# A change to a kernel

A Trainium2 kernel in raw Bass. Each change is traced through the code before it is run; then its result is given, and at the end why.

## The inputs

From the reference program:

~~~python
kernel_name = 'mk_xattn_seq_d1_seqx_r8_47dd1f'
~~~

The reference program's inputs, by name, type and shape:

~~~text
x: float32 [128, 64, 128]
ctx_1024: float32 [128, 64, 128]
L0_xattn_kW: float32 [3, 128, 128]
L0_xattn_kb: float32 [3, 128]
L0_xattn_vW: float32 [3, 128, 128]
L0_xattn_vb: float32 [3, 128]
L0_xattn_oW: float32 [3, 128, 128]
L0_xattn_ob: float32 [3, 128]
L0_xattn_gammas: float32 [3, 8, 1, 1]
L0_xattn_alphas: float32 [3, 8, 64, 2]
L0_xattn_ln1_g: float32 [3, 128]
L0_xattn_ln1_b: float32 [3, 128]
L0_xattn_w1: float32 [3, 512, 128]
L0_xattn_b1: float32 [3, 512]
L0_xattn_w2: float32 [3, 128, 512]
L0_xattn_b2: float32 [3, 128]
L0_xattn_ln2_g: float32 [3, 128]
L0_xattn_ln2_b: float32 [3, 128]
L0_xattn_gumbel_E: float32 [3, 8, 64, 2]
~~~

## The kernel

This version passes the check below. Parts that the changes do not touch are left out, as marked.

~~~python
from contextlib import ExitStack
import concourse.bass as bass
from concourse import mybir
ALU = mybir.AluOpType
ACT = mybir.ActivationFunctionType
AX_X = mybir.AxisListType.X
F32 = mybir.dt.float32
BF16 = mybir.dt.bfloat16
P = 128
B, S, D, H, DFF, L = 128, 64, 128, 8, 512, 3
DK = D // H
BT = P // S
TB = 4
GROUPS = B // (BT * TB)
TOK = TB * P
BB = BT * TB
HP = H // 2
VW = 2 * DK + 2
FC = DFF // P
STEPS = L * TB
NEG = -1e32
TINY = 1e-30
EPS_LN = 1e-5
EPS_LOG = 1e-5
TE_MIN = 1e-5
BMASK = (1, 1, 0)
SKEW = 2 * S
PARTS = 3
SCHEDULE = {
    1: [("acc", 0, -1, 0), ("acc", 0, -1, 1), ("acc", 0, -1, 2)], 2: [("ff2", 0, -1, 0)], 3: [("attT", 1, -1, 0)],
    4: [("var", 0, -1, 2)], 5: [("proj", 1, -1, 0)], 7: [("key", 1, 0, 0)],
    8: [("value", 0, 0, 0), ("value", 1, 0, 0)], 9: [("var", 1, -1, 1), ("attT", 2, -2, 0)], 10: [("proj", 2, -2, 0)],
    13: [("var", 2, -2, 1)], 16: [("key", 2, -1, 0)], 17: [("value", 2, -1, 0), ("ff1", 2, -2, 0)],
    19: [("acc", 2, -2, 0), ("ff1", 2, -2, 1)], 20: [("ff1", 2, -2, 2)], 21: [("ff1", 2, -2, 3)],
    22: [("acc", 2, -2, 1)], 23: [("acc", 2, -2, 2)], 24: [("ff2", 2, -2, 0)],
    25: [("attT", 0, 0, 0), ("var", 2, -2, 2)], 26: [("proj", 0, 0, 0)],
    28: [("var", 0, 0, 1)], 29: [("key", 0, 1, 0)], 32: [("ff1", 0, 0, 0)], 33: [("ff1", 0, 0, 1)],
    34: [("ff1", 0, 0, 2), ("ff1", 0, 0, 3)],
}
NORMED = ("proj", "ff2")
ORDER = [job for part in sorted(SCHEDULE) for job in SCHEDULE[part]]
JOB_BANKS = 3
def spread_banks():
    left, banks = [0] * JOB_BANKS, []
    for turn in range(2):
        banks = []
        for part in sorted(SCHEDULE):
            for kind, layer, c, chunk in SCHEDULE[part]:
                if kind == "ff2" or (kind == "acc" and chunk > 0):
                    banks.append(banks[ORDER.index(("acc", layer, c, 0))])
                    continue
                life = 1.5
                if kind in ("proj", "acc"):
                    which = 1 if kind == "proj" else 2
                    var = next(p for p, jobs in SCHEDULE.items() for j in jobs if j[:2] == ("var", layer) and j[3] == which)
                    life = (var - part) % (PARTS * STEPS) + 2.5
                banks.append(min(range(JOB_BANKS), key=lambda n: left[n]))
                left[banks[-1]] = turn * PARTS * STEPS + part + life + 0.01 * len(banks)
    return banks
BANK = spread_banks()
OLDEST = min(job[2] for job in ORDER)
FIRST_ROUND, LOOP_FROM, LOOP_TO, LAST_ROUND = -1, -OLDEST, GROUPS - 2, GROUPS - 1 - OLDEST
def exists(i, c):
    return not isinstance(i, int) or 0 <= i + c < GROUPS
def line(i, a, b):
    return i * a + b
def block_no(i, layer, c):
    if isinstance(i, int):
        k = i + c
        return 2 * min(k + 2, GROUPS) + k if layer == 2 else 2 * k + max(k - 1, 0) + layer
    return line(i, 3, 3 * c + (4 if layer == 2 else layer - 1))
def tile_no(i, layer, c, t):
    if isinstance(i, int):
        return TB * block_no(i, layer, c) + t
    return line(i, 3 * TB, TB * (3 * c + (4 if layer == 2 else layer - 1)) + t)
def ffn_no(i, layer, c):
    if isinstance(i, int):
        k = i + c
        return min(k + 2, GROUPS) + k if layer == 2 else k + max(k - 1, 0)
    return line(i, 2, 2 * c + (2 if layer == 2 else -1))
def norm_no(i, layer, c, which):
    norms = [(n, job) for n, job in enumerate(ORDER) if job[0] in NORMED]
    place, own = next((n, job[2]) for n, job in norms if job[:2] == (NORMED[which - 1], layer))
    i, past = i + (c - own), LOOP_FROM
    def before(last):
        return sum(exists(n, job[2]) and (n < last or j < place)
                   for n in range(FIRST_ROUND, last + 1) for j, job in norms)
    return before(i) if isinstance(i, int) else line(i, len(norms), before(past) - past * len(norms))
def job_count(i, kind, layer, c, chunk=0):
    if kind == "ff1":
        if isinstance(i, int):
            return FC * ffn_no(i, layer, c) + chunk + 1
        return line(i, 2 * FC, FC * (2 * c + (2 if layer == 2 else -1)) + chunk + 1)
    if kind in ("acc", "ff2"):
        return ffn_no(i, layer, c) + 1
    if kind == "var":
        return norm_no(i, layer, c, chunk) + 1
    return block_no(i, layer, c) + 1
def after(eng, sem, count):
    if not isinstance(count, int) or count > 0:
        eng.wait_ge(sem, count)
def jobs_in(part, late=0):
    past, part = divmod(part - late, PARTS * STEPS)
    return [(ORDER.index(j), j[0], j[1], j[2] + past, j[3]) for j in SCHEDULE.get(part, [])]
def at_step(r):
    d, r = divmod(r, STEPS)
    layer = r // TB
    return layer, d - (layer == 2), r % TB
def rounds(eng, step):
    for i in range(FIRST_ROUND, LOOP_FROM):
        for r in range(STEPS):
            step(i, r)
    with eng.Fori(LOOP_FROM, LOOP_TO) as i:
        for r in range(STEPS):
            step(i, r)
    for i in range(LOOP_TO, LAST_ROUND + 1):
        for r in range(STEPS):
            step(i, r)
def build(nc, x, ctx, kW, vW, oW, vectors, gammas, alphas, w1, b1, w2, gumbel, out):
    with ExitStack() as stack:
        def sb(name, shape, dt=F32):
            return stack.enter_context(nc.sbuf_tensor(name, shape, dt))
        def sem(name):
            return stack.enter_context(nc.semaphore(name))
        psS = [stack.enter_context(nc.psum_tensor(f"psS{n}", [P, TOK], F32)) for n in range(2)]
        psT = stack.enter_context(nc.psum_tensor("psT", [P, TOK], F32))
        psO = stack.enter_context(nc.psum_tensor("psO", [P, TOK], F32))
        psE = stack.enter_context(nc.psum_tensor("psE", [P, TOK], F32))
        psJ = [stack.enter_context(nc.psum_tensor(f"psJ{n}", [P, TOK], F32)) for n in range(JOB_BANKS)]
        identf = sb("identf", [P, P])
        twins = sb("twins", [P, P], BF16)
        mask_bias = sb("mask_bias", [P, L, H * S], BF16)
        causal_bias = sb("causal_bias", [P, 2, H * S], BF16)
        keep = sb("keep", [P, 2, H * S])
        decay = sb("decay", [P, L, H * S])
        kWT = sb("kWT", [P, L, D])
        vWT = sb("vWT", [P, L, D])
        oWT = sb("oWT", [P, L, D])
        w1T = sb("w1T", [P, 2, DFF])
        w2T = sb("w2T", [P, 2, FC, D])
        cols = sb("cols", [P, 8, L])
        HKB, VB, OB, G1, B1, BF2, G2, B2 = range(8)
        b1c = sb("b1c", [P, L, FC])
        small = sb("small", [P, 4])
        xT = sb("xT", [P, 2, TOK])
        x1T = sb("x1T", [P, TOK])
        xfT = sb("xfT", [P, TOK])
        yT = sb("yT", [P, TOK])
        kh = sb("kh", [P, L, TOK])
        kx = [sb(f"kx{n}", [P, HP, TOK]) for n in range(L)]
        vx = [sb(f"vx{n}", [P, BB, HP, VW]) for n in range(L)]
        E = [sb(f"E{n}", [P, H * S + 1]) for n in range(TB)]
        W = [sb(f"W{n}", [P, H * S]) for n in range(TB)]
        raw = [sb(f"raw{n}", [P, H * S]) for n in range(TB)]
        PT = [sb(f"PT{n}", [P, HP, P]) for n in range(2)]
        tree = [sb(f"tree{n}", [P, H, n]) for n in (32, 16, 8)]
        neg1 = sb("neg1", [P, TB, H])
# ... lines 158 to 182 left out
        skew = nc.dram_tensor("skew", [L * H, S * (SKEW + 1)], F32, kind="Internal").ap()
# ... lines 184 to 196 left out
        max1_done = sem("max1_done")
# ... lines 198 to 200 left out
        raw_done = sem("raw_done")
# ... lines 202 to 208 left out
        root_done = sem("root_done")
        te_done = sem("te_done")
        logits_done = sem("logits_done")
        max2_done = sem("max2_done")
        shift2_done = sem("shift2_done")
        logitsT_ready = sem("logitsT_ready")
        probs_done = sem("probs_done")
        weighted_ready = sem("weighted_ready")
        rden2_done = sem("rden2_done")
        att_done = sem("att_done")
        kinds = ("key", "value", "attT", "proj", "var", "ff1", "ff2")
        ready = {k: sem(f"{k}_ready") for k in kinds}
        done = {k: sem(f"{k}_done") for k in kinds}
        x_loaded = [sem(f"x_loaded{n}") for n in range(2)]
        kx_filled = [sem(f"kx_filled{n}") for n in range(L)]
        padded = sem("padded")
        scaled = sem("scaled")
        square_done = sem("square_done")
        rstd_done = sem("rstd_done")
        affine_done = sem("affine_done")
        stored = sem("stored")
        x_groups = (ctx, x)
        def first(i, c):
            return isinstance(i, int) and i + c == 0
        def per_head(ap):
            return ap.rearrange("p (h k) -> p h k", h=H)
        def over_keys(ap):
            return ap.unsqueeze(2).to_broadcast([P, H, S])
        def bank_free(eng, i, place):
            n, back = place, 0
            while not isinstance(i, int) or i + back >= FIRST_ROUND:
                n -= 1
                if n < 0:
                    n, back = len(ORDER) - 1, back - 1
                kind, layer, c, chunk = ORDER[n]
                if BANK[n] == BANK[place] and exists(i, c + back):
                    assert kind != "acc"
                    if kind in NORMED:
                        after(eng, scaled, norm_no(i, layer, c + back, 1 + NORMED.index(kind)) + 1)
                    else:
                        reads = BT * 2 if kind == "value" else 1
                        after(eng, done[kind], job_count(i, kind, layer, c + back, chunk) * reads)
                    return
        ffn = {0: 0, 2: 1}
        block = stack.enter_context(nc.Block())
        @block.sync
        def _(sp):
# ... lines 256 to 264 left out
            def step(i, r):
                for part in range(PARTS * r, PARTS * r + PARTS):
                    for _, kind, layer, c, _ in jobs_in(part, 1):
                        if kind == "proj" and layer < 2 and exists(i, c) and exists(i, c + 1):
                            sp.wait_ge(ready["proj"], job_count(i, "proj", layer, c))
                            sp.dma_start(xT[:, layer], x_groups[layer][i + (c + 1)]).then_inc(x_loaded[layer], 16)
                        if kind == "key" and exists(i, c):
                            sp.wait_ge(done["key"], job_count(i, "key", layer, c))
                            if first(i, c):
                                sp.wait_ge(layer_zeroed, layer + 1)
                            for h in range(H):
                                rows = slice(h * DK, (h + 1) * DK)
                                sp.dma_start(kx[layer][rows, h % HP, :], kh[rows, layer, :]).then_inc(kx_filled[layer], 16)
                    for _, kind, layer, c, which in jobs_in(part, 2):
                        if kind == "var" and (layer, which) == (2, 2) and exists(i, c):
                            sp.wait_ge(affine_done, line(i, 1, c + 1))
                            sp.dma_start(out[i + c], outT[:]).then_inc(stored, 16)
# ... lines 282 to 285 left out
        def _(pe):
            def transposes(dst, parts, sem_):
                for n, src in enumerate(parts):
                    last = nc.tensor.transpose(dst[:, n * P:(n + 1) * P], src, identf[:])
                last.then_inc(sem_, 1)
            def centred_transposes(dst, parts):
                for n, src in enumerate(parts):
                    last = nc.tensor.matmul(dst[:, n * P:(n + 1) * P], src, centre[:], start=True, stop=True)
                last.then_inc(wT_ready, 1)
            pe.wait_ge(setup_pool, CENTRE_DONE)
            pe.wait_ge(weights_loaded, WEIGHT_LOADS * 16)
            centred_transposes(psJ[2], [oWn[:, l, :] for l in range(L)])
            for n in range(2):
                centred_transposes(psJ[n], [w2n[:, n, c * P:(c + 1) * P] for c in range(FC)])
            def column(k, first_one, more=()):
                nc.tensor.matmul(psT[:, k], *first_one, start=True, stop=not more, skip_group_check=True)
                for n, (weights, at, vector) in enumerate(more):
                    nc.tensor.matmul(psT[:, at], weights, vector, start=False, stop=n == len(more) - 1, skip_group_check=True)
            column(slice(OB * L, OB * L + L), (centre[:], cols[:, OB, :]), [(centre[:], slice(OB * L + 2, OB * L + 3), cols[:, B1, 1:2])])
            column(slice(BF2 * L, BF2 * L + L), (centre[:], cols[:, BF2, :]),
                   [(centre[:], slice(BF2 * L + l, BF2 * L + l + 1), cols[:, B1, l:l + 1]) for l in (0, 2)])
            column(slice(0, L), (identf[:], cols[:, HKB, :]), [(kWT[:, 2], slice(2, 3), cols[:, B1, 1:2])])
            column(slice(L, 2 * L), (identf[:], cols[:, VB, :]), [(vWT[:, 2], slice(L + 2, L + 3), cols[:, B2, 0:1])])
            for n, l in enumerate((0, 2)):
                at = 8 * L + n * FC
                column(slice(at, at + FC), (identf[:], b1c[:, l, :]),
                       [(w1T[:, n, k * P:(k + 1) * P], slice(at + k, at + k + 1), cols[:, B1, l:l + 1]) for k in range(FC)])
            nc.tensor.matmul(psT[:, TOK - 1:TOK], identf[:], cols[:, HKB, 0:1], start=True, stop=True).then_inc(wT_ready, 1)
            pe.wait_ge(wT_done, WT_DONE)
            def over_batches(ap):
                return ap.unsqueeze(1).to_broadcast([S, BT, HP * S])
            def halves(x):
                return slice(x * S, (x + 1) * S), slice(x * HP * S, (x + 1) * HP * S)
            def scores(i, layer, c, t):
                if t % 2:
                    return
                n = tile_no(i, layer, c, t)
                after(pe, raw_done, n)
                if t == 0:
                    pe.wait_ge(done["key"], job_count(i, "key", layer, c))
                    pe.wait_ge(kx_filled[layer], line(i, 16 * H, 16 * H * (c + 1)))
                    if first(i, c):
                        pe.wait_ge(mask_ready, BT * (layer + 1))
                for x in range(2):
                    half, own = halves(x)
                    nc.tensor.matmul(psS[x][:], twins[half], over_batches(mask_bias[half, layer, own]),
                                     start=True, stop=False, skip_group_check=True)
                for j in range(BT):
                    for b in range(BT):
                        first_token = (t * BT + j * BT + b) * S
                        tok = slice(first_token, first_token + S)
                        for x in range(2):
                            half, _ = halves(x)
                            last = nc.tensor.matmul(psS[x][b * S:(b + 1) * S, j * HP * S:(j + 1) * HP * S], kh[half, layer, tok],
                                                    kx[layer][half, :, tok], start=False, stop=True, skip_group_check=True)
                            if (j, b) == (BT - 1, BT - 1):
                                last.then_inc(scores_ready, 1)
            def causal(i, layer, c, t):
                n = tile_no(i, layer, c, t)
                x = t % 2
                half, own = halves(x)
                pe.wait_ge(shift1_done, n + 1)
                nc.tensor.matmul(psS[x][:], twins[half], causal_bias[half, BMASK[layer]], start=False, stop=True,
                                 skip_group_check=True).then_inc(causal_ready, 1)
            def logitsT(i, layer, c, t):
                n = tile_no(i, layer, c, t)
                after(pe, probs_done, n)
                pe.wait_ge(shift2_done, n + 1)
                transposes(psT, [W[t][:, g * P:(g + 1) * P] for g in range(HP)], logitsT_ready)
            def weighted(i, layer, c, t):
                n = tile_no(i, layer, c, t)
                after(pe, att_done, n)
                if t == 0:
                    pe.wait_ge(done["value"], job_count(i, "value", layer, c) * BT * 2)
                pe.wait_ge(probs_done, n + 1)
                for g in range(HP):
                    for b in range(BT):
                        last = nc.tensor.matmul(psO[b * S:(b + 1) * S, g * VW:(g + 1) * VW],
                                                PT[t % 2][:, g, b * S:(b + 1) * S], vx[layer][:, (t // 2) * HP + (g // 2) * BT + b, (t % 2) * 2 + g % 2, :],
                                                start=True, stop=True)
                last.then_inc(weighted_ready, 1)
            def job(i, place, kind, layer, c, chunk):
                dst = psJ[BANK[place]]
                if kind != "ff2" and (kind != "acc" or chunk == 0):
                    bank_free(pe, i, place)
                count = lambda k, l=layer, cc=c: job_count(i, k, l, cc)
                if kind == "key":
                    if layer == 2:
                        pe.wait_ge(scaled, norm_no(i, 1, c, 1) + 1)
                        src = x1T[:]
                    else:
                        pe.wait_ge(x_loaded[layer], line(i, 16, 16 * (c + 1)))
                        src = xT[:, layer]
                    nc.tensor.matmul(dst[:], kWT[:, layer], src, start=True, stop=True).then_inc(ready[kind], 1)
                elif kind == "value":
                    if layer == 2:
                        pe.wait_ge(scaled, norm_no(i, 0, c, 2) + 1)
                        src = yT
                    else:
                        src = xT[:, layer]
                    for t in range(TB):
                        last = nc.tensor.matmul(dst[:, t * P:(t + 1) * P], src[:, t * P:(t + 1) * P], vWT[:, layer],
                                                start=True, stop=True)
                    last.then_inc(ready[kind], 1)
                elif kind == "attT":
                    pe.wait_ge(att_done, tile_no(i, layer, c, TB))
                    transposes(dst, [att[:, layer, t, :] for t in range(TB)], ready[kind])
                elif kind == "proj":
                    nc.tensor.matmul(dst[:], centre_g[:, 1] if layer == 2 else centre[:], x1T[:] if layer == 2 else xT[:, layer],
                                     start=True, stop=False)
                    pe.wait_ge(done["attT"], count("attT"))
                    if layer == 2:
                        pe.wait_ge(padded, line(i, 1, c + 1))
                    nc.tensor.matmul(dst[:], oWT[:, layer], attT[:], start=False, stop=True).then_inc(ready[kind], 1)
                elif kind == "var":
                    pe.wait_ge(square_done, job_count(i, kind, layer, c, chunk))
                    nc.tensor.matmul(dst[:], average[:], square[:], start=True, stop=True).then_inc(ready[kind], 1)
                elif kind == "ff1":
                    pe.wait_ge(scaled, norm_no(i, layer, c, 1) + 1)
                    nc.tensor.matmul(dst[:], w1T[:, ffn[layer], chunk * P:(chunk + 1) * P], xfT[:],
                                     start=True, stop=True).then_inc(ready[kind], 1)
                elif kind in ("acc", "ff2"):
                    if kind == "ff2":
                        chunk = FC - 1
                    if chunk == 0:
                        nc.tensor.matmul(dst[:], centre_g[:, layer], xfT[:], start=True, stop=False)
                    pe.wait_ge(done["ff1"], job_count(i, "ff1", layer, c, chunk))
                    last = nc.tensor.matmul(dst[:], w2T[:, ffn[layer], chunk, :], hT[:, chunk, :],
                                            start=False, stop=(kind == "ff2"))
                    if kind == "ff2":
                        last.then_inc(ready[kind], 1)
            def stage(i, r, lag, work):
                layer, c, t = at_step(r - lag)
                if exists(i, c):
                    work(i, layer, c, t)
            def jobs(i, part):
                for one in jobs_in(part):
                    if exists(i, one[3]):
                        job(i, *one)
            def step(i, r):
                jobs(i, PARTS * r)
                stage(i, r, 3, logitsT)
                jobs(i, PARTS * r + 1)
                stage(i, r, 0, causal)
                stage(i, r, -1, scores)
                jobs(i, PARTS * r + 2)
                stage(i, r, 3, weighted)
            rounds(pe, step)
        @block.scalar
        def _(act):
            tiny, eps_log, one, eps_ln = (small[:, n:n + 1] for n in range(4))
            nc.scalar.preload_act_table_set("natural_log_exp_and_others")
            act.wait_ge(setup_pool, 1)
            act.wait_ge(loaded, 32)
            nc.scalar.activation(ge[:].rearrange("p s c -> p (s c)"), ge[:].rearrange("p s c -> p (s c)"),
                                 ACT.Ln, bias=eps_log[0:L * H]).then_inc(setup_act, 1)
            act.wait_ge(setup_dve, MASK_ROWS)
            nc.scalar.dma_start(bass.AP(skew.tensor, 0, [[S * (SKEW + 1), L * H], [SKEW + 1, S], [1, SKEW]]),
                                hidden[:].unsqueeze(1).to_broadcast([L * H, S, SKEW])).then_inc(skew_written, 16)
            act.wait_ge(gammas_loaded, 16)
            nc.scalar.activation(gam[:, 1, :], gam[:, 0, :], ACT.Abs).then_inc(setup_act, 1)
            act.wait_ge(setup_act, 2)
            nc.scalar.activation(gam[:, 2, :], gam[:, 1, :], ACT.Exp, scale=-1.0).then_inc(setup_act, 1)
            act.wait_ge(setup_act, 3)
            nc.scalar.activation(gam[:, 3, :], gam[:, 2, :], ACT.Ln, bias=one).then_inc(setup_act, 1)
            act.wait_ge(skew_written, 16)
            for n in range(BT):
                nc.scalar.dma_start(shifted_mask[n * S:(n + 1) * S].rearrange("p l h k -> p (l h) k"),
                                    bass.AP(skew.tensor, S, [[SKEW, S], [S * (SKEW + 1), L * H], [1, S]])).then_inc(skew_read, 16)
            act.wait_ge(weights_loaded, WEIGHT_LOADS * 16)
            targets = [(oWT[:].rearrange("p l d -> p (l d)"), psJ[2][:, 0:L * D]),
                       (w2T[:, 0].rearrange("p c d -> p (c d)"), psJ[0][:]), (w2T[:, 1].rearrange("p c d -> p (c d)"), psJ[1][:])]
            for n, (dst, src) in enumerate(targets):
                act.wait_ge(wT_ready, n + 1)
                nc.scalar.copy(dst, src).then_inc(wT_done, 1)
            act.wait_ge(wT_ready, 4)
            nc.scalar.mul(cols[:, HKB, :], psT[:, 0:L], 0.5).then_inc(wT_done, 1)
            for dst, src in ((cols[:, VB, :], psT[:, L:2 * L]), (cols[:, OB, :], psT[:, OB * L:OB * L + L]),
                             (cols[:, BF2, :], psT[:, BF2 * L:BF2 * L + L]), (b1c[:, 0, :], psT[:, 8 * L:8 * L + FC]),
                             (b1c[:, 2, :], psT[:, 8 * L + FC:8 * L + 2 * FC])):
                nc.scalar.copy(dst, src).then_inc(wT_done, 1)
            for dst, src, n, l in ((kWT[:, 2], kWT[:, 2], G1, 1), (vWT[:, 2], vWT[:, 2], G2, 0), (w1T[:, 0], w1T[:, 0], G1, 0),
                                   (w1T[:, 1], w1T[:, 1], G1, 2), (centre_g[:, 0], centre[:], G1, 0),
                                   (centre_g[:, 1], centre[:], G1, 1), (centre_g[:, 2], centre[:], G1, 2)):
                nc.scalar.activation(dst, src, ACT.Copy, scale=cols[:, n, l:l + 1]).then_inc(wT_done, 1)
            act.wait_ge(wT_done, WT_DONE)
            def exp1(i, layer, c, t):
                n = tile_no(i, layer, c, t)
                act.wait_ge(shift1_done, n + 1)
                nc.scalar.activation(E[t][:, 0:H * S], E[t][:, 0:H * S], ACT.Exp).then_inc(exp1_done, 1)
            def keep_raw(i, layer, c, t):
                n = tile_no(i, layer, c, t)
                act.wait_ge(causal_ready, n + 1)
                after(act, logits_done, n + 1 - TB)
                nc.scalar.copy(raw[t][:], psS[t % 2][:]).then_inc(raw_done, 1)
            def logs(i, layer, c, t):
                n = tile_no(i, layer, c, t)
                act.wait_ge(dist_done, n + 1)
                nc.scalar.activation(W[t][:], W[t][:], ACT.Ln, bias=tiny).then_inc(log_done, 1)
            def roots(i, layer, c, t):
                n = tile_no(i, layer, c, t)
                act.wait_ge(log_done, n + 1)
                nc.scalar.activation(W[t][:], W[t][:], ACT.Exp, scale=0.5).then_inc(root_done, 1)
            def decays(i, layer, c, t):
                n = tile_no(i, layer, c, t)
                act.wait_ge(root_done, n + 1)
                after(act, logits_done, n)
                nc.scalar.activation(psE[:], W[t][:], ACT.Exp, scale=-1.0).then_inc(te_done, 1)
            def probs(i, layer, c, t):
                n = tile_no(i, layer, c, t)
                act.wait_ge(logitsT_ready, n + 1)
                after(act, weighted_ready, n + 1 - 2)
                nc.scalar.activation(PT[t % 2][:].rearrange("p g q -> p (g q)"), psT[:], ACT.Exp).then_inc(probs_done, 1)
            def job(i, place, kind, layer, c, chunk):
                src = psJ[BANK[place]]
                mine = job_count(i, kind, layer, c, chunk)
                column = lambda n: cols[:, n, layer:layer + 1]
                if kind == "acc":
                    return
                act.wait_ge(ready[kind], mine)
                if kind == "key":
                    after(act, scores_ready, tile_no(i, layer, c - 1, TB) if exists(i, c - 1) else 0)
                    nc.scalar.activation(kh[:, layer], src[:], ACT.Identity, scale=0.5, bias=column(HKB)).then_inc(done[kind], 1)
                elif kind == "value":
                    after(act, weighted_ready, tile_no(i, layer, c - 1, TB) if exists(i, c - 1) else 0)
                    if first(i, c):
                        act.wait_ge(layer_zeroed, layer + 1)
                    for b in range(BT):
                        for e in range(2):
                            nc.scalar.copy(
                                vx[layer][e * S:(e + 1) * S].rearrange("p (t b) g c -> p t b g c", b=BT)[:, :, b, :, e * (DK + 1):e * (DK + 1) + DK],
                                src[b * S:(b + 1) * S].rearrange("p (t g e d) -> p t g e d", t=TB, g=HP, e=2)[:, :, :, e, :]
                            ).then_inc(done[kind], 1)
                elif kind == "attT":
                    after(act, ready["proj"], mine - 1)
                    nc.scalar.activation(attT[:], src[:], ACT.Identity, bias=column(VB)).then_inc(done[kind], 1)
                    if layer == 2:
                        act.wait_ge(done[kind], mine)
                        if first(i, c):
                            act.wait_ge(setup_pool, KEEP_DONE)
                        nc.scalar.copy(attT[:].rearrange("p (b q) -> p b q", b=BB)[:, :, 0:1],
                                       zeros[:, 0:BB].unsqueeze(2)).then_inc(padded, 1)
                elif kind in NORMED:
                    n = norm_no(i, layer, c, 1 + NORMED.index(kind))
                    after(act, ready["var"], n)
                    nc.scalar.activation(square[:], src[:], ACT.Square,
                                         bias=column(OB if kind == "proj" else BF2)).then_inc(square_done, 1)
                elif kind == "var":
                    after(act, scaled, mine - 1)
                    nc.scalar.activation(rstd[:], src[:], ACT.Ln, bias=eps_ln).then_inc(done[kind], 1)
                elif kind == "ff1":
                    after(act, ready["ff2"], ffn_no(i, layer, c))
                    if first(i, c):
                        act.wait_ge(mask_ready, BT * L)
                    nc.scalar.activation(hT[:, chunk], src[:], ACT.Relu, bias=b1c[:, layer, chunk:chunk + 1]).then_inc(done[kind], 1)
            def inverse_deviation(i, layer, c, which):
                n = norm_no(i, layer, c, which)
                act.wait_ge(done["var"], n + 1)
                nc.scalar.activation(rstd[:], rstd[:], ACT.Exp, scale=-0.5).then_inc(rstd_done, 1)
            def stage(i, r, lag, work):
                layer, c, t = at_step(r - lag)
                if exists(i, c):
                    work(i, layer, c, t)
            def jobs(i, part):
                for one_job in jobs_in(part, 1):
                    if exists(i, one_job[3]):
                        job(i, *one_job)
            def norms(i, part):
                for _, kind, layer, c, which in jobs_in(part, 1):
                    if kind == "var" and exists(i, c):
                        inverse_deviation(i, layer, c, which)
            def step(i, r):
                stage(i, r, 2, roots)
                jobs(i, PARTS * r)
                stage(i, r, 2, decays)
                norms(i, PARTS * r)
                jobs(i, PARTS * r + 1)
                norms(i, PARTS * r + 1)
                stage(i, r, 3, probs)
                stage(i, r, 0, exp1)
                stage(i, r, 0, keep_raw)
                jobs(i, PARTS * r + 2)
                stage(i, r, 1, logs)
                norms(i, PARTS * r + 2)
            rounds(act, step)
        @block.vector
        def _(dve):
            count = [0]
            def setup(ins):
                count[0] += 1
                ins.then_inc(setup_dve, 1)
                dve.wait_ge(setup_dve, count[0])
            def zero(n):
                setup(nc.vector.memset(vx[n][:].rearrange("p b g c -> p (b g c)"), 0.0))
                for e in range(2):
                    setup(nc.vector.memset(vx[n][e * S:(e + 1) * S, :, :, e * (DK + 1) + DK:(e + 1) * (DK + 1)], 1.0))
                nc.vector.memset(kx[n][:].rearrange("p h t -> p (h t)"), 0.0).then_inc(layer_zeroed, 1)
            setup(nc.vector.memset(hidden[:, 0:S], 0.0))
            for t in range(TB):
                setup(nc.vector.memset(E[t][:, H * S:H * S + 1], 0.0))
            dve.wait_ge(setup_act, 1)
            setup(nc.vector.tensor_tensor(al[:], al[:], ge[:], ALU.subtract))
            setup(nc.vector.tensor_tensor(hidden[:, S:SKEW], al[:, :, 0], al[:, :, 1], ALU.is_ge))
            setup(nc.vector.tensor_scalar(hidden[:], hidden[:], NEG, None, ALU.mult))
            assert count[0] == MASK_ROWS, count[0]
            zero(0)
            dve.wait_ge(setup_act, 4)
            setup(nc.vector.scalar_tensor_tensor(gam[:, 4, :], gam[:, 0, :], 0.0, gam[:, 3, :], ALU.max, ALU.add))
            setup(nc.vector.tensor_tensor(gam[:, 4, :], gam[:, 4, :], gam[:, 4, :], ALU.mult))
            dve.wait_ge(setup_pool, CENTRE_DONE)
            for l in range(L):
                setup(nc.vector.tensor_tensor(per_head(decay[:, l]), per_head(dist_ij[:]),
                                              over_keys(gam[:, 4, l * H:(l + 1) * H]), ALU.mult))
            zero(1)
            dve.wait_ge(wT_done, WEIGHTS_DONE)
            zero(2)
            assert count[0] == SETUP_DVE, count[0]
            dve.wait_ge(setup_pool, KEEP_DONE)
            def over(n, k):
                return n * 3 + k
            def max1(i, layer, c, t):
                dve.wait_ge(scores_ready, tile_no(i, layer, c, t) + 1)
                nc.vector.tensor_reduce(neg1[:, t], per_head(psS[t % 2][:]), AX_X, ALU.max, negate=True).then_inc(max1_done, 1)
            def shift1(i, layer, c, t):
                n = tile_no(i, layer, c, t)
                dve.wait_ge(max1_done, n + 1)
                after(dve, tree_step, over(n - TB, 1))
                nc.vector.tensor_tensor(per_head(E[t][:, 0:H * S]), per_head(psS[t % 2][:]), over_keys(neg1[:, t]),
                                        ALU.add).then_inc(shift1_done, 1)
            def scan(i, layer, c, t):
                n = tile_no(i, layer, c, t)
                dve.wait_ge(exp1_done, n + 1)
                after(dve, logitsT_ready, n + 1 - TB)
                nc.vector.tensor_tensor_scan(W[t][:, ::-1], E[t][:, 1:H * S + 1][:, ::-1], keep[:, BMASK[layer]][:, ::-1],
                                             0.0, ALU.add, ALU.mult).then_inc(scan_done, 1)
            def den1_of(i, layer, c, t):
                dve.wait_ge(tree_step, over(tile_no(i, layer, c, t), 3))
                nc.vector.tensor_reduce(den1[:, t], tree[2][:], AX_X, ALU.add).then_inc(den1_done, 1)
            def rden1_of(i, layer, c, t):
                dve.wait_ge(den1_done, tile_no(i, layer, c, t) + 1)
                nc.vector.reciprocal(rden1[:, t], den1[:, t]).then_inc(rden1_done, 1)
            def logits(i, layer, c, t):
                n = tile_no(i, layer, c, t)
                dve.wait_ge(te_done, n + 1)
                dve.wait_ge(raw_done, n + 1)
                nc.vector.scalar_tensor_tensor(W[t][:], psE[:], TE_MIN, raw[t][:], ALU.max, ALU.mult).then_inc(logits_done, 1)
            def max2(i, layer, c, t):
                dve.wait_ge(logits_done, tile_no(i, layer, c, t) + 1)
                nc.vector.tensor_reduce(neg2[:, t], per_head(W[t][:]), AX_X, ALU.max, negate=True).then_inc(max2_done, 1)
            def shift2(i, layer, c, t):
                dve.wait_ge(max2_done, tile_no(i, layer, c, t) + 1)
                nc.vector.tensor_tensor(per_head(W[t][:]), per_head(W[t][:]), over_keys(neg2[:, t]), ALU.add).then_inc(shift2_done, 1)
            att_parts = psO[:, 0:HP * VW].rearrange("p (h c) -> p h c", h=H)
            def per_j(ap):
                return ap.rearrange("p (j h) d -> p j h d", j=BT)
            def rden2_of(i, layer, c, t):
                dve.wait_ge(weighted_ready, tile_no(i, layer, c, t) + 1)
                nc.vector.reciprocal(rden2[:, t].unsqueeze(2), att_parts[:, :, DK:DK + 1]).then_inc(rden2_done, 1)
            def attend(i, layer, c, t):
                dve.wait_ge(rden2_done, tile_no(i, layer, c, t) + 1)
                if t == 0:
                    after(dve, ready["attT"], job_count(i, "attT", layer, c - 1) if exists(i, c - 1) else 0)
                first_pair, own = t // 2 * 2, slice(t % 2 * D // 2, (t % 2 + 1) * D // 2)
                nc.vector.tensor_tensor(att[:, layer, first_pair:first_pair + BT, own].rearrange("p j (h d) -> p j h d", h=HP),
                                        per_j(att_parts[:, :, 0:DK]), per_j(rden2[:, t].unsqueeze(2).to_broadcast([P, H, DK])),
                                        ALU.mult).then_inc(att_done, 1)
            def scale(i, place, layer, c, which):
                n = norm_no(i, layer, c, which)
                centred = psJ[BANK[next(m for m, job in enumerate(ORDER) if job[:2] == (NORMED[which - 1], layer))]]
# ... lines 655 to 671 left out
                nc.vector.scalar_tensor_tensor(dst[:], centred[:], cols[:, bias, layer:layer + 1], rstd[:],
                                               ALU.add, ALU.mult).then_inc(scaled, 1)
            def stage(i, r, lag, *work):
                layer, c, t = at_step(r - lag)
                if exists(i, c):
                    for one in work:
                        one(i, layer, c, t)
            def affine(i, place, layer, c, which):
                if (layer, which) != (2, 2):
                    return
                dve.wait_ge(scaled, norm_no(i, layer, c, which) + 1)
                after(dve, stored, line(i, 16, 16 * c))
                nc.vector.tensor_scalar(outT[:], normed[:], cols[:, G2, 2:3], cols[:, B2, 2:3],
                                        ALU.mult, ALU.add).then_inc(affine_done, 1)
            def norms(i, part, late, work):
                for place, kind, layer, c, which in jobs_in(part, late):
                    if kind == "var" and exists(i, c):
                        work(i, place, layer, c, which)
            def step(i, r):
                stage(i, r, 1, scan)
                stage(i, r, 0, max1)
                stage(i, r, 1, den1_of)
                stage(i, r, 0, shift1)
                stage(i, r, 1, rden1_of)
                norms(i, PARTS * r, 2, scale)
                stage(i, r, 4, rden2_of)
                norms(i, PARTS * r + 1, 2, scale)
                norms(i, PARTS * r, 2, affine)
                norms(i, PARTS * r + 1, 2, affine)
                stage(i, r, 4, attend)
                stage(i, r, 2, logits)
                stage(i, r, 2, max2)
                stage(i, r, 2, shift2)
                norms(i, PARTS * r + 2, 2, scale)
                norms(i, PARTS * r + 2, 2, affine)
            rounds(dve, step)
        @block.gpsimd
        def _(pool):
            count = [0]
            def setup(ins):
                count[0] += 1
                ins.then_inc(setup_pool, 1)
                pool.wait_ge(setup_pool, count[0])
# ... lines 715 to 746 left out
            for l in range(L):
                for n in range(BT):
                    rows = slice(n * S, (n + 1) * S)
                    nc.gpsimd.affine_select(out=per_head(mask_bias[rows, l]), in_=shifted_mask[rows, l], compare_op=ALU.is_ge,
                                                  fill=0.0, base=-BMASK[l], pattern=[[0, H], [1, S]], channel_multiplier=-1).then_inc(mask_ready, 1)
                    pool.wait_ge(mask_ready, BT * l + n + 1)
            pool.wait_ge(setup_dve, SETUP_DVE)
            def sums(k):
                half = (32, 16, 8)[k]
                def work(i, layer, c, t):
                    n = tile_no(i, layer, c, t)
                    if k == 0:
                        pool.wait_ge(exp1_done, n + 1)
                    after(pool, tree_step, n * 3 + k)
                    if k == 2:
                        after(pool, den1_done, n)
                    src = per_head(E[t][:, 0:H * S]) if k == 0 else tree[k - 1][:]
                    nc.gpsimd.tensor_tensor(tree[k][:], src[:, :, 0:half], src[:, :, half:2 * half], ALU.add).then_inc(tree_step, 1)
                return work
            def decayed(i, layer, c, t):
                n = tile_no(i, layer, c, t)
                pool.wait_ge(scan_done, n + 1)
                own = decay[:, layer, t % 2 * HP * S:(t % 2 + 1) * HP * S].unsqueeze(1).to_broadcast([P, BT, HP * S])
                w = W[t][:].rearrange("p (j k) -> p j k", j=BT)
                nc.gpsimd.tensor_tensor(w, w, own, ALU.mult).then_inc(decay_done, 1)
            def distances(i, layer, c, t):
                n = tile_no(i, layer, c, t)
                pool.wait_ge(decay_done, n + 1)
                pool.wait_ge(rden1_done, n + 1)
                nc.gpsimd.tensor_tensor(per_head(W[t][:]), per_head(W[t][:]), over_keys(rden1[:, t]), ALU.mult).then_inc(dist_done, 1)
            def stage(i, r, lag, work):
                layer, c, t = at_step(r - lag)
                if exists(i, c):
                    work(i, layer, c, t)
            def step(i, r):
                stage(i, r, 2, distances)
                stage(i, r, 1, sums(0))
                stage(i, r, 1, sums(1))
                stage(i, r, 1, sums(2))
                stage(i, r, 1, decayed)
            rounds(pool, step)
WEIGHT_LOADS = 7
WEIGHTS_DONE = 3
WT_DONE = WEIGHTS_DONE + 6 + 7
MASK_ROWS = 1 + TB + 3
SETUP_DVE = MASK_ROWS + 2 + L + 3 * L
CENTRE_DONE = 6
KEEP_DONE = CENTRE_DONE + 3 + 8 + 2
_INS = ["x", "ctx_1024", "L0_xattn_kW", "L0_xattn_vW", "L0_xattn_oW", "vectors", "L0_xattn_gammas", "L0_xattn_alphas",
        "L0_xattn_w1", "L0_xattn_b1", "L0_xattn_w2", "L0_xattn_gumbel_E"]
_COLS = ["L0_xattn_kb", "L0_xattn_vb", "L0_xattn_ob", "L0_xattn_ln1_g", "L0_xattn_ln1_b", "L0_xattn_b2", "L0_xattn_ln2_g",
# ... lines 798 to 811 left out
def kernel(**inputs):
# ... lines 813 to 818 left out
    for name, a in laid_out(_np, inputs).items():
        arrays[f"in_{name}"] = a
        args.append(nc.dram_tensor(f"in_{name}", a.shape, _mybir.dt.from_np(a.dtype), kind="ExternalInput").ap())
    out = nc.dram_tensor("out_0", (GROUPS, D, TOK), F32, kind="ExternalOutput").ap()
# ... lines 823 to 826 left out
~~~

## The check

Each version is built for the chip and then run in the instruction-level simulator with its race detector on. The run must end, and the outputs must be finite and agree with the reference within bounds. A version can fail by a data race, a semaphore race, a deadlock, NaN or inf, wrong values, a read of memory that it has not written, or a refusal by the build. The simulator fills memory that was never written with NaN and refuses most reads of bytes that still belong to an earlier tile.

## Change 1, to the kernel above

~~~diff
--- before.py
+++ after.py
@@ -40,6 +40,7 @@
 NORMED = ("proj", "ff2")
 ORDER = [job for part in sorted(SCHEDULE) for job in SCHEDULE[part]]
 JOB_BANKS = 3
+S_BANKS = 3
 def spread_banks():
     left, banks = [0] * JOB_BANKS, []
     for turn in range(2):
@@ -122,10 +123,9 @@
             return stack.enter_context(nc.sbuf_tensor(name, shape, dt))
         def sem(name):
             return stack.enter_context(nc.semaphore(name))
-        psS = [stack.enter_context(nc.psum_tensor(f"psS{n}", [P, TOK], F32)) for n in range(2)]
+        psS = [stack.enter_context(nc.psum_tensor(f"psS{n}", [P, TOK], F32)) for n in range(S_BANKS)]
         psT = stack.enter_context(nc.psum_tensor("psT", [P, TOK], F32))
         psO = stack.enter_context(nc.psum_tensor("psO", [P, TOK], F32))
-        psE = stack.enter_context(nc.psum_tensor("psE", [P, TOK], F32))
         psJ = [stack.enter_context(nc.psum_tensor(f"psJ{n}", [P, TOK], F32)) for n in range(JOB_BANKS)]
         identf = sb("identf", [P, P])
         twins = sb("twins", [P, P], BF16)
@@ -227,6 +227,8 @@
         rstd_done = sem("rstd_done")
         affine_done = sem("affine_done")
         stored = sem("stored")
+        def bank(layer, t):
+            return psS[(layer * TB + t) % S_BANKS]
         x_groups = (ctx, x)
         def first(i, c):
             return isinstance(i, int) and i + c == 0
@@ -320,7 +322,7 @@
                 if t % 2:
                     return
                 n = tile_no(i, layer, c, t)
-                after(pe, raw_done, n)
+                after(pe, raw_done, n - 1)
                 if t == 0:
                     pe.wait_ge(done["key"], job_count(i, "key", layer, c))
                     pe.wait_ge(kx_filled[layer], line(i, 16 * H, 16 * H * (c + 1)))
@@ -328,7 +330,7 @@
                         pe.wait_ge(mask_ready, BT * (layer + 1))
                 for x in range(2):
                     half, own = halves(x)
-                    nc.tensor.matmul(psS[x][:], twins[half], over_batches(mask_bias[half, layer, own]),
+                    nc.tensor.matmul(bank(layer, t + x)[:], twins[half], over_batches(mask_bias[half, layer, own]),
                                      start=True, stop=False, skip_group_check=True)
                 for j in range(BT):
                     for b in range(BT):
@@ -336,7 +338,7 @@
                         tok = slice(first_token, first_token + S)
                         for x in range(2):
                             half, _ = halves(x)
-                            last = nc.tensor.matmul(psS[x][b * S:(b + 1) * S, j * HP * S:(j + 1) * HP * S], kh[half, layer, tok],
+                            last = nc.tensor.matmul(bank(layer, t + x)[b * S:(b + 1) * S, j * HP * S:(j + 1) * HP * S], kh[half, layer, tok],
                                                     kx[layer][half, :, tok], start=False, stop=True, skip_group_check=True)
                             if (j, b) == (BT - 1, BT - 1):
                                 last.then_inc(scores_ready, 1)
@@ -345,7 +347,7 @@
                 x = t % 2
                 half, own = halves(x)
                 pe.wait_ge(shift1_done, n + 1)
-                nc.tensor.matmul(psS[x][:], twins[half], causal_bias[half, BMASK[layer]], start=False, stop=True,
+                nc.tensor.matmul(bank(layer, t)[:], twins[half], causal_bias[half, BMASK[layer]], start=False, stop=True,
                                  skip_group_check=True).then_inc(causal_ready, 1)
             def logitsT(i, layer, c, t):
                 n = tile_no(i, layer, c, t)
@@ -426,8 +428,8 @@
                 jobs(i, PARTS * r)
                 stage(i, r, 3, logitsT)
                 jobs(i, PARTS * r + 1)
+                stage(i, r, -1, scores)
                 stage(i, r, 0, causal)
-                stage(i, r, -1, scores)
                 jobs(i, PARTS * r + 2)
                 stage(i, r, 3, weighted)
             rounds(pe, step)
@@ -477,7 +479,7 @@
                 n = tile_no(i, layer, c, t)
                 act.wait_ge(causal_ready, n + 1)
                 after(act, logits_done, n + 1 - TB)
-                nc.scalar.copy(raw[t][:], psS[t % 2][:]).then_inc(raw_done, 1)
+                nc.scalar.copy(raw[t][:], bank(layer, t)[:]).then_inc(raw_done, 1)
             def logs(i, layer, c, t):
                 n = tile_no(i, layer, c, t)
                 act.wait_ge(dist_done, n + 1)
@@ -489,8 +491,9 @@
             def decays(i, layer, c, t):
                 n = tile_no(i, layer, c, t)
                 act.wait_ge(root_done, n + 1)
+                after(act, probs_done, n)
                 after(act, logits_done, n)
-                nc.scalar.activation(psE[:], W[t][:], ACT.Exp, scale=-1.0).then_inc(te_done, 1)
+                nc.scalar.activation(psT[:], W[t][:], ACT.Exp, scale=-1.0).then_inc(te_done, 1)
             def probs(i, layer, c, t):
                 n = tile_no(i, layer, c, t)
                 act.wait_ge(logitsT_ready, n + 1)
@@ -556,14 +559,14 @@
                         inverse_deviation(i, layer, c, which)
             def step(i, r):
                 stage(i, r, 2, roots)
+                stage(i, r, 3, probs)
+                stage(i, r, 1, keep_raw)
                 jobs(i, PARTS * r)
                 stage(i, r, 2, decays)
                 norms(i, PARTS * r)
                 jobs(i, PARTS * r + 1)
                 norms(i, PARTS * r + 1)
-                stage(i, r, 3, probs)
                 stage(i, r, 0, exp1)
-                stage(i, r, 0, keep_raw)
                 jobs(i, PARTS * r + 2)
                 stage(i, r, 1, logs)
                 norms(i, PARTS * r + 2)
@@ -605,12 +608,12 @@
                 return n * 3 + k
             def max1(i, layer, c, t):
                 dve.wait_ge(scores_ready, tile_no(i, layer, c, t) + 1)
-                nc.vector.tensor_reduce(neg1[:, t], per_head(psS[t % 2][:]), AX_X, ALU.max, negate=True).then_inc(max1_done, 1)
+                nc.vector.tensor_reduce(neg1[:, t], per_head(bank(layer, t)[:]), AX_X, ALU.max, negate=True).then_inc(max1_done, 1)
             def shift1(i, layer, c, t):
                 n = tile_no(i, layer, c, t)
                 dve.wait_ge(max1_done, n + 1)
                 after(dve, tree_step, over(n - TB, 1))
-                nc.vector.tensor_tensor(per_head(E[t][:, 0:H * S]), per_head(psS[t % 2][:]), over_keys(neg1[:, t]),
+                nc.vector.tensor_tensor(per_head(E[t][:, 0:H * S]), per_head(bank(layer, t)[:]), over_keys(neg1[:, t]),
                                         ALU.add).then_inc(shift1_done, 1)
             def scan(i, layer, c, t):
                 n = tile_no(i, layer, c, t)
@@ -628,7 +631,7 @@
                 n = tile_no(i, layer, c, t)
                 dve.wait_ge(te_done, n + 1)
                 dve.wait_ge(raw_done, n + 1)
-                nc.vector.scalar_tensor_tensor(W[t][:], psE[:], TE_MIN, raw[t][:], ALU.max, ALU.mult).then_inc(logits_done, 1)
+                nc.vector.scalar_tensor_tensor(W[t][:], psT[:], TE_MIN, raw[t][:], ALU.max, ALU.mult).then_inc(logits_done, 1)
             def max2(i, layer, c, t):
                 dve.wait_ge(logits_done, tile_no(i, layer, c, t) + 1)
                 nc.vector.tensor_reduce(neg2[:, t], per_head(W[t][:]), AX_X, ALU.max, negate=True).then_inc(max2_done, 1)
~~~

### Trace

**Step 1. The hunks in order.**
- `S_BANKS = 3`. `psS` grows from 2 to 3 tensors and `psE` is dropped. `bank(layer, t)` picks `psS[(layer*4+t) % 3]`.
- `scores` waits `raw_done` for n-1 instead of n. Its writes go to `bank(layer, t + x)`.
- `causal`, `keep_raw`, `max1` and `shift1` use `bank(layer, t)`.
- PE step order: `scores` (lag -1) now precedes `causal` (lag 0).
- `decays` writes `psT` and gains `after(act, probs_done, n)`. `logits` reads `psT`.
- ACT step order: `probs` (lag 3) moves from after `jobs(3r+1)` to before `jobs(3r)`. `keep_raw` moves to lag 1, also before `jobs(3r)`.

**Step 2. PSUM space.** The total was 2+1+1+1+3 = 8 banks. It is now 3+1+1+3 = 8 banks, and each tensor is 512 fp32 = 2 KiB. It fits.

**Step 3. Does `scores` overwrite a live bank?** At odd step r it writes tiles r+1 and r+2, in banks (r+1)%3 and (r+2)%3. Tile r holds r%3, which differs from both. The wait is for `raw_done` r, so tiles up to r-1 are copied, and those include the earlier owners r-2 and r-1.
- First trip: tiles 0 and 1 take banks 0 and 1 with no wait. Tiles 2 and 3 take banks 2 and 0 after `raw_done` 1, when tile 0 has been copied.
- Twelve steps per round is 0 mod 3, so the rotation carries over between full rounds.
- Skipped layer 2, round 0: tile 7 has bank 1, and the next pair (tiles 8, 9) takes banks 0 and 1 with only `raw_done` 7. PE has by then run `logitsT` of tile 7 at step 10, behind `pe.wait_ge(shift2_done, n + 1)`. DVE reached that through `dve.wait_ge(raw_done, n + 1)`, so tile 7 was copied. The question closes there.

**Step 4. Accumulation bits in the rotated banks.** The mask matmul with `start=True` covers all 128 partitions and 512 columns, and later matmuls add to it. The Trainium skill's page on PSUM says that `first_mm` clears only its own bank. Scores for other tiles therefore cannot disturb tile r before `causal` adds to it.

**Step 5. Does sharing `psT` race?** `decays(n)` follows `probs_done` n, so the read of `psT` by `probs(n-1)` is over. `logits(n)` waits `te_done`. `logitsT(n)` waits `shift2_done` n+1, which DVE raises after `logits(n)`. All three hand-overs are ordered. ScalarE writes fp32 to PSUM and VectorE takes one PSUM tensor input, `psT`, so both operands are legal.

**Step 6. Can the ACT reorder block itself through the tile pipeline?** At ACT step r, `probs(r-3)` needs `logitsT(r-3)` from PE step r. That needs `shift2` from DVE step r-1, which needs `decays(r-3)` from ACT step r-1. That much is acyclic. `keep_raw(r-1)` needs `causal(r-1)` from PE step r-1, which is also fine. However, PE step r runs `jobs(i, PARTS * r)` before `logitsT`. Does any job of part 3r wait on an ACT job that now stands behind `probs`? ACT handles schedule part p at part p+1, so the critical case is a PE job at part 3r that needs the ACT reader of a part 3r-1 job.

**Step 7. Bank assignment by hand.** This follows `spread_banks` in turn 0 from left = [0,0,0].
- Part 1 acc: bank 0, life 3+2.5, left 6.51. Chunks 1 and 2 and `ff2` share it.
- Part 3 attT: bank 1, 4.55. Part 4 var: bank 2, 5.56.
- Part 5 proj: bank 1, life 4+2.5, 11.57.
- Part 7 key: bank 2, 8.58.
- Part 8 value layer 0: left [6.51, 11.57, 8.58], so bank 0, 9.59. Value layer 1: bank 2, 9.60.
- Part 9 `var(1,-1,1)`: left [9.59, 11.57, 9.60], so bank 0, 10.61. attT layer 2: bank 2.

Does the final turn agree? The rest of turn 0:
- part 10: bank 0, 15.63; part 13: bank 2, 14.64; part 16: bank 1, 17.65
- part 17: bank 2, 18.66 and bank 0, 18.67
- part 19: bank 1, 27.68 and bank 2, 20.69; part 20: bank 0, 21.70; part 21: bank 2, 22.71
- part 25: bank 0, 26.75 and bank 2, 26.76; part 26: bank 0, 30.77; part 28: bank 2, 29.78
- part 29: bank 1, 30.79; part 32: bank 2, 33.80; part 33: bank 0, 34.81
- part 34: bank 1, 35.82 and bank 2, 35.83

Turn 1 starts from [34.81, 35.82, 35.83]. It picks 0, 1, 2, 1, 2 and then value in banks 0 and 2, with left [45.59, 47.57, 45.60] before part 9. `var(1,-1,1)` again takes bank 0.

**Step 8. The wait of that var.** For its place, `bank_free` walks back. Value layer 1 has bank 2 and does not match. Value layer 0 has bank 0 and matches, giving `after(eng, done[kind], job_count(...) * reads)` with reads = 4. PE at step 3, in `jobs(i, 9)`, must therefore see the ACT copies of value layer 0 of the same round.

**Step 9. Real numbers in round i = 1.** In round 0 the var has i+c = -1 and does not exist, so nothing blocks there. In round 1 it exists (group 0).
- `block_no(1,0,0)` = 2, so the wait is `done["value"]` ≥ 3*4 = 12.
- Completed so far: layers 0 and 1 of group 0, which is 8. Value layer 2 in round 0 did not exist. The missing 4 come only from ACT's value job for layer 0 of group 1.
- That job is schedule part 8, `jobs_in(9, 1)`, so it runs in ACT step 3's `jobs(i, 9)`.
- ACT step 3 now runs `roots` and then `stage(i, r, 3, probs)` first. The tile is layer 0, c 0, t 0, with n = 4*2 = 8, so it waits for `logitsT_ready` ≥ 9.
- Eight tiles have been transposed so far. The ninth increment is PE's `logitsT` of step 3, issued after `jobs(i, 9)`.

PE waits for ACT's value copies, ACT waits for PE's `logitsT`, and both queues wait in program order. Before the change ACT ran `jobs(9)` ahead of `probs`, so the cycle did not exist. No other engine increments either semaphore.

**Step 10. Remaining places.** PE part 10 `proj` needs ACT's attT of part 10, but PE issues `logitsT` before that, so it does not block. The attT at part 9 shares bank 2 with value layer 1 and would form the same cycle from round 2. The left-out lines in `scale` and the setup cannot raise `done["value"]` to 12, because ACT's value job is printed whole.

**Step 11. Weighing.** Bank rotation and `psT` sharing are ordered, and nothing earlier in rounds -1 and 0 appears to fail. The cycle in round 1, step 3 depends on no timing, because both blocked waits have a single producer each. The forecast is a hang there, before any wrong value or race is met.

Verdict before the run: it deadlocks (chance of passing: 4 in 100).

### Result

The version deadlocked.

~~~text
DeadlockException: Deadlock detected!
simulate(): machine quiescent with 5 timeline(s) still parked — deadlock:
  Core 0: ACT waits for PE, PE waits for ACT.
  The program has branches, so an instruction said to be still to come may never run.
  Core 0: ACT is stuck at I-2684 (EventSemaphore, just before kernel.py:501): logitsT_ready (Sem130) is 8 and must be >= 9. PE I-608 (Matmult, kernel.py:291) would add 1, but comes 6 instructions after I-601, where PE is stuck; 51 more instructions would add to it.
  Core 0: PE is stuck at I-601 (EventSemaphore, just before kernel.py:404): value_done (Sem143) is 8 and must be >= 12. ACT I-2691 (TensorCopy, kernel.py:518) would add 1, but comes 5 instructions after I-2684, where ACT is stuck; 51 more instructions would add to it.
  Core 0: DVE is stuck at I-4315 (EventSemaphore, just before kernel.py:634): te_done (Sem126) is 9 and must be >= 10. ACT I-2704 (Activation, kernel.py:496) would add 1, but comes 15 instructions after I-2684, where ACT is stuck; 50 more instructions would add to it.
  Core 0: PL is stuck at I-5944 (EventSemaphore, just before kernel.py:767): exp1_done (Sem115) is 11 and must be >= 12. ACT I-2711 (Activation, kernel.py:477) would add 1, but comes 19 instructions after I-2684, where ACT is stuck; 48 more instructions would add to it.
  Core 0: SP is stuck at I-107 (EventSemaphore, just before kernel.py:279): key_done (Sem142) is 4 and must be >= 5. ACT I-2745 (Activation, kernel.py:511) would add 1, but comes 38 instructions after I-2684, where ACT is stuck; 10 more instructions would add to it.
~~~

## Trying a fix

Step 9 found it: ACT at I-2684 has `logitsT_ready` 8 of 9, and PE at I-601 has `value_done` 8 of 12. ACT needs `jobs(i, PARTS * r)` ahead of `probs`, yet `probs` ahead of `decays` for `psT`. That also cures the attT case of Step 10.

~~~diff
--- before.py
+++ after.py
@@ -560,7 +560,7 @@
             def step(i, r):
                 stage(i, r, 2, roots)
-                stage(i, r, 3, probs)
                 stage(i, r, 1, keep_raw)
                 jobs(i, PARTS * r)
+                stage(i, r, 3, probs)
                 stage(i, r, 2, decays)
                 norms(i, PARTS * r)
~~~

ACT now raises `done["value"]` to 12 before it waits for `logitsT_ready` 9, so PE passes `jobs(i, 9)` and issues `logitsT`. `decays` still follows `probs`, so its wait for `probs_done` can be met, and that wait keeps the sharing of `psT` ordered. PE jobs of part 3r + 1 may need ACT work behind both, but `logitsT` precedes them. No count or bank changes. What remains is a race in the rotated banks or `psT` that the hang hid, and the traced waits appear to cover both. Chance of passing: 89 in 100.

The patched version passed the check.

The two runs differ only in the place of `probs`, so they confirm that `probs` ahead of `jobs(i, PARTS * r)` made the hang, and that the rotated banks and the shared `psT` pass with it mended; the patched version was not run on a chip. The patch cures the fault. It gives up one part of the change, `probs` ahead of `jobs(i, PARTS * r)`, while `keep_raw` stays ahead of those jobs. No run tested the move of `keep_raw`, or any other hunk, alone.

## Why change 1 failed

The deciding rule, from code and message, is that each queue stops at its own wait, so a wait must not stand ahead of the work that its producer needs first. Before the change ACT ran `jobs(i, PARTS * r)` ahead of `probs`, and that protected the bank wait, which the first kernel has too. The Trainium skill's page "Debugging Trainium Hangs" lists unsatisfiable semaphore waits as a cause of hangs. The two waits here depend on each other whatever the timing, so a chip would hang too (not run).

The trace in hindsight. The forecast was right. Step 9 decided it, resting on the bank table of step 7 and the question in step 6. The result confirms step 9 directly, and shows that no earlier wait or detected race stopped the run. Step 10 named a second instance, which the failing version never reached; in the patched version ACT's value copies come ahead of `probs` there as well. The patched version's pass also supports steps 3 to 5 on bank rotation and `psT` sharing, in the simulator.

To carry over. When a consumer stage moves ahead of a group of jobs in one engine's queue, check the producer engine's order too. If the producer issues that stage's input behind any wait that needs the delayed group, such as the bank-free wait here, the two queues block each other.
